# A change to a kernel

A Trainium2 kernel in raw Bass. Each change is traced through the code before it is run; then its result is given, and at the end why.

## The inputs

From the reference program:

~~~python
kernel_name = 'mk_flamingo_gated_d1_seqx_r2_3d3e7c'
~~~

The reference program's inputs, by name, type and shape:

~~~text
x: float32 [8, 224, 1024]
ctx_2048: float32 [8, 750, 1024]
g_xattn: float32 [1]
g_ffn: float32 [1]
L0_xattn_Wq: float32 [1024, 1024]
L0_xattn_Wk: float32 [1024, 1024]
L0_xattn_Wv: float32 [1024, 1024]
L0_ffn_w1: float32 [2816, 1024]
L0_ffn_w2: float32 [2816, 1024]
L0_ffn_w3: float32 [1024, 2816]
~~~

## The kernel

This version passes the check below. Parts that the changes do not touch are left out, as marked.

~~~python
from contextlib import ExitStack
import concourse.bass as bass
from concourse import mybir
ALU = mybir.AluOpType
ACT = mybir.ActivationFunctionType
AX_X = mybir.AxisListType.X
F32 = mybir.dt.float32
F32R = mybir.dt.float32r
F16 = mybir.dt.float16
BF16 = mybir.dt.bfloat16
P = 128
B, S, D = 8, 224, 1024
SK = 750
NH, DH = 32, 32
F = 2816
KC = D // P
TOK = B * S
NT = TOK // P
KT, KW = 6, 125
G, HG = 4, 8
GC = HG * DH
# ... lines 22 to 31 stand in the diff
CH = ((0, 512), (512, 512), (1024, 512), (1536, 256))
MP = 2 * P
NM = TOK // MP
WPAIRS = 3 * FJ // 2
LN_EPS, RMS_EPS, Q_EPS = 1e-5, 1e-6, 1e-8
SCALE = float(DH) ** -0.5
ROOT = float(DH) ** 0.5
LN128 = 4.852030263919617
def wait(eng, sem, n):
# ... lines 41 to 47 stand in the diff
    hid_d = nc.dram_tensor("hidden", [P, FJ, 2, TOK], F16, kind="Internal").ap()
    top = ExitStack()
    def sem(name):
        return top.enter_context(nc.semaphore(name))
    def sb(scope, name, shape, dt):
        return scope.enter_context(nc.sbuf_tensor(name, shape, dt))
    with top:
        ident = sb(top, "ident", [P, P], F32)
        identh = sb(top, "identh", [P, P], F16)
        ones = sb(top, "ones", [P, P], F32)
        mhalf = sb(top, "mhalf", [P, 16], F32)
        mone = sb(top, "mone", [P, HG], F32)
# ... lines 60 to 66 left out
        oraw = sb(top, "oraw", [P, 2, 2, HG, VW], F32)
        osum = sb(top, "osum", [P, HG, DH], F32)
        oinv = sb(top, "oinv", [P, HG], F32)
        oatt = sb(top, "oatt", [P, 2, 2, HG, DH], F32)
# ... lines 71 to 74 left out
        ps = top.enter_context(nc.psum_tensor("ps", [P, 8, 512], F32))
        def bank(b, dt=F32):
            v = ps[:, b, :]
            return v if dt == F32 else v.bitcast(dt)
# ... lines 79 to 82 left out
        pa = ExitStack()
        wqraw = sb(pa, "wqraw", [P, 4, D], F32)
        wqhi = sb(pa, "wqhi", [P, KC, D], F32R)
        wqlo = sb(pa, "wqlo", [P, KC, D], F32R)
        xraw = sb(pa, "xraw", [P, 2, D], F32)
        xn = sb(pa, "xn", [P, D], F32)
        xhi = sb(pa, "xhi", [P, 2, D], F32R)
# ... lines 90 to 97 stand in the diff
        xrs = sb(pa, "xrs", [P, 2, 1], F32)
        qss = sb(pa, "qss", [P, 16], F32)
        qms = sb(pa, "qms", [P, 16], F32)
        qrs = sb(pa, "qrs", [P, 16], F32)
        pa.close()
        pb = ExitStack()
        craw = sb(pb, "craw", [P, 3, KC, KW], F32)
        chi = sb(pb, "chi", [P, 2, KC, KW], F32R)
        clo = sb(pb, "clo", [P, 2, KC, KW], F32R)
        kst = sb(pb, "kst", [P, 2, HG, SK], F16)
        val = sb(pb, "val", [P, 2, KT, HG, VW], BF16)
        qT = sb(pb, "qT", [P, 2, HG, S], F16)
        pf = sb(pb, "pf", [P, 6, 2 * S], F32)
        phi = sb(pb, "phi", [P, 6, 2, S], F16)
# ... lines 112 to 122 stand in the diff
        def ln_slot_memory(scope, n):
            return (sb(scope, f"cx{n}", [LT, D], F32), sb(scope, f"ca{n}", [LT, D], F32),
                    sb(scope, f"cn{n}", [LT, 2, D], F16))
        ln_mem = {2: ln_slot_memory(top, 2), 3: ln_slot_memory(top, 3)}
        early = ExitStack()
        ln_mem[1] = ln_slot_memory(early, 1)
# ... lines 129 to 132 left out
        xnTh = sb(pc, "xnTh", [P, KC, TOK], F16)
        xnTl = sb(pc, "xnTl", [P, KC, TOK], F16)
        stage = sb(pc, "stage", [LT, 4, 2, D], F16)
# ... lines 136 to 140 left out
        hh = sb(pc, "hh", [P, 2, 2, 512], F16)
        pc.close()
        pd = ExitStack()
        hid1 = sb(pd, "hid1", [P, FJ, 2, MP], F16)
        x1b = sb(pd, "x1b", [P, 2, D], F32)
        sb(pd, "unused", [P, 2 * KC * TOK * 2 // 4 - FJ * MP - 2 * D], F32)
        hid = (sb(pd, "hid0", [P, FJ, 2, MP], F16), hid1)
# ... lines 148 to 156 left out
        xhi_ready = sem("xhi_ready"); xlo_ready = sem("xlo_ready")
        q_ready = sem("q_ready"); qsq_ready = sem("qsq_ready"); qss_ready = sem("qss_ready")
        qms_ready = sem("qms_ready"); qrs_ready = sem("qrs_ready"); qhat_ready = sem("qhat_ready")
        qhi_ready = sem("qhi_ready"); qlo_ready = sem("qlo_ready"); qT_ready = sem("qT_ready")
        qTa_ready = sem("qTa_ready"); qTb_ready = sem("qTb_ready")
        q_saved = [sem(f"q_saved{i}") for i in range(2)]
# ... lines 163 to 173 stand in the diff
        plo_ready = sem("plo_ready"); pv_done = sem("pv_done"); o_ready = sem("o_ready")
        pool_step = sem("pool_step"); att_ready = sem("att_ready")
        att_saved = [sem(f"att_saved{i}") for i in range(2)]
        gsum_ready = sem("gsum_ready"); gmat_ready = sem("gmat_ready")
        gall_ready = sem("gall_ready"); thr_step = sem("thr_step")
        lx_in = [sem(f"lx_in{i}") for i in range(4)]
# ... lines 180 to 197 left out
        def units(eng, unit, group=None):
            for u in range(U):
                if group and u % B == 0:
                    group(u // B)
                unit(u, u % 2, min(u, 2), u % B, u // B, u >= (G - 1) * B + LNLAG)
            unit(U, 0, U, None, None, False)
            unit(U + 1, 1, U + 1, None, None, False)
        def projects(k):
            return k < U
        def attends(k, r, lag):
            return (k >= 2 or (k == 1 and r >= lag)) and k <= U or (k == U + 1 and r < lag)
        def behind(k, t, n):
            if k == 0:
                return t >= n
            return k < U or (k == U and t < n)
        LN_FIRST = {10: 2, 11: 4, 12: 7, 13: 8}
        LN_SLOT = {10: 2, 11: 3, 12: 1, 13: 0, 14: 2, 15: 3}
        def ln_tiles(u, k, t, ln, stage):
            after = {"add": 0, "stats": 1, "norm": 2, "low": 2 if ln else 3}[stage]
            if ln:
                i = 2 * (u - (G - 1) * B - LNLAG)
                return [i + h for h in range(2) if t - 3 * h == after]
            return [i for i, n in LN_FIRST.items() if k >= U and n == (k - U) * KT + t - after]
# ... lines 221 to 229 left out
        def phase_b_over(eng):
            eng.wait_ge(pv_done, NQ * U)
            eng.wait_ge(o_ready, 8 * U)
# ... lines 233 to 235 left out
        def _(sp):
# ... lines 237 to 239 left out
            for kc in range(KC):
                if kc >= 4:
                    sp.wait_ge(wqlo_ready, kc - 3)
                sp.dma_start(wqraw[:, kc % 4, :], wq_d[:, kc, :]).then_inc(wq_in[kc % 4], 16)
            sp.dma_start(wkraw[:, :, :], wkv_d[0, :, :, :]).then_inc(wk_in, 16)
            def save_q(h, i, c):
# ... lines 246 to 253 stand in the diff
                    sp.dma_start(xraw[:, par, :], x_d[i + 2, :, :]).then_inc(x_in[par], 16)
                if not (isinstance(i, int) and i == 0):
                    save_q(2 * i - 2, i - 1, 0)
                    save_q(2 * i - 1, i - 1, 1)
            def load_ctx(T, slot, idx):
                wait(sp, clo_ready, T - 2)
# ... lines 260 to 263 left out
                load_ctx(t, t, t)
            for c in range(2):
                save_q(2 * NT - 2 + c, NT - 1, c)
            for c in range(2):
                sp.wait_ge(q_saved[c], 32 * NT)
# ... lines 269 to 277 stand in the diff
                    sp.dma_start(wraw[:, 1 - s, m, :], wffn_d[m * (FJ // 2) + j, :, s, :]).then_inc(w_in[s], 16)
            def ln_load(i):
                s, b = ln_slot(i), i // 2
                if ln_slot(i) == 0:
                    sp.wait_ge(wklo_ready, KC * G)
                else:
                    sp.wait_ge(kv_ready, KT * U)
                sp.wait_ge(att_saved[b % 2], 32 * (((G - 1) * B + b) // 2 + 1) - (16 if i == NL - 2 else 0))
                wait(sp, ln_saved[s], 32 * ln_uses(i))
                cx, ca, _ = ln_mem[s]
                sp.dma_start(cx[:, :], x_d.rearrange("i p d -> (i p) d")[i * LT:i * LT + LT, :]
                             ).then_inc(lx_in[s], 16)
                for g in range(G):
                    r0 = LT * (i % 2)
                    sp.dma_start(ca[:, GC * g:GC * g + GC], att_d[g * B + b, r0:r0 + LT, :]).then_inc(lx_in[s], 16)
            def ln_save(i):
                s = ln_slot(i)
                _, ca, cn = ln_mem[s]
# ... lines 296 to 311 stand in the diff
                            i = 2 * (b - LNLAG) + t // 4
                            if i:
                                ln_save(i - 1)
                            ln_load(i)
                        if t == 2:
                            if k >= 2:
                                sp.wait_ge(gsum_ready, u * 2 - 2)
# ... lines 319 to 328 stand in the diff
                    save_att(U - 2, 0)
# ... lines 330 to 336 stand in the diff
            def prefetch_w(g):
                sp.wait_ge(wklo_ready, KC * g)
                sp.dma_start(wkraw[:, :, :], wkv_d[g, :, :, :]).then_inc(wk_in, 16)
            for u in range(U):
                g = u // B
                unit_b(u, u % 2, min(u, 2), u % B, g, u >= (G - 1) * B + LNLAG)
                if u == 0 or (u % B == 1 and 0 < g < G - 1):
                    prefetch_w(g + 1)
            unit_b(U, 0, U, None, None, False)
            unit_b(U + 1, 1, U + 1, None, None, False)
# ... lines 347 to 355 left out
            save_att(U - 1, 1, (0,))
# ... lines 357 to 359 left out
            save_att(U - 1, 1, (1,))
# ... lines 361 to 372 left out
            def load_hid(m, par):
                sp.dma_start(hid[par][:, :, :, :], hid_d[:, :, :, bass.ds(m * MP, MP)]).then_inc(hid_in[par], 16)
            def save_hid(j, s, last=False):
                for c, (c0, n) in enumerate(CH):
# ... lines 377 to 382 left out
                    sp.dma_start(hid_d[:, j, :, c0:c0 + n], hh[:, c % 2, :, 0:n]).then_inc(hid_saved[c % 2], 16)
# ... lines 384 to 392 left out
            def load_x1(m, tt):
                sp.dma_start(x1b[:, tt, :], x1_d[bass.ds(m * MP + tt * P, P), :]).then_inc(x1_in[tt], 16)
            def save_out(m, tt):
                sp.wait_ge(ob_ready, m * 2 + tt + 1)
                sp.dma_start(out_d[bass.ds(m * MP + tt * P, P), :], ob[:, tt, :]).then_inc(out_saved[tt], 16)
            load_hid(1, 1)
            for tt in range(2):
                load_x1(0, tt)
            def step_d(m, par, more_x1, more_hid):
# ... lines 402 to 404 left out
                for tt in range(2):
                    save_out(m, tt)
                    if more_x1:
                        load_x1(m + 1, tt)
# ... lines 409 to 414 left out
            for tt in range(2):
                sp.wait_ge(out_saved[tt], 16 * NM)
        @block.gpsimd
        def _(pool):
            pool.memset(ident[:, :], 0.0).then_inc(pool_step, 1)
            pool.memset(identh[:, :], 0.0).then_inc(pool_step, 1)
# ... lines 421 to 424 left out
            pool.memset(rmseps[:, :], DH * RMS_EPS).then_inc(consts_ready, 1)
            pool.wait_ge(pool_step, 2)
            for m in (ident, identh):
# ... lines 428 to 453 left out
            def k_rstd(T):
                pool.wait_ge(kss_ready, T + 1)
                wait(pool, krs_ready, T)
                pool.tensor_tensor(kms[0:KW, :], kss[0:KW, :], rmseps[0:KW, 0:HG], ALU.add
                                   ).then_inc(kms_ready, 1)
                pool.wait_ge(kms_ready, T + 1)
                wait(pool, khat_ready, T)
                pool.tensor_tensor(krs[0:KW, :], kms[0:KW, :], mhalf[0:KW, 0:HG], ALU.pow
# ... lines 462 to 468 stand in the diff
                    pool.wait_ge(o_ready, a * 8 + 8)
                    wait(pool, att_saved[par], (a - par) * 16)
                wait(pool, att_ready, a * 2 + qt)
                pool.tensor_tensor(osum[0:n, :, :], o[:, :, 0:DH], o[:, :, 2 * DH:3 * DH], ALU.add
                                   ).then_inc(o_step, 1)
                pool.wait_ge(o_step, done + 1)
                pool.tensor_tensor(osum[0:n, :, :], osum[0:n, :, :], o[:, :, DH:2 * DH], ALU.add
                                   ).then_inc(o_step, 1)
                pool.tensor_tensor(oinv[0:n, :], o[:, :, 3 * DH], mone[0:n, :], ALU.pow).then_inc(o_step, 1)
                pool.wait_ge(o_step, done + 3)
                pool.tensor_tensor(oinv[0:n, :], oinv[0:n, :], tanhs[0:n, 0:1].to_broadcast([n, HG]), ALU.mult
                                   ).then_inc(o_step, 1)
                pool.wait_ge(o_step, done + 4)
                pool.tensor_tensor(oatt[0:n, par, qt, :, :], osum[0:n, :, :],
                                   oinv[0:n, :].unsqueeze(2).to_broadcast([n, HG, DH]), ALU.mult
                                   ).then_inc(att_ready, 1)
            def ln_add(i):
                s = ln_slot(i)
                cx, ca, _ = ln_mem[s]
# ... lines 488 to 496 left out
            def ln_low(i):
                cx, _, cn = ln_mem[ln_slot(i)]
                pool.wait_ge(cnh_ready, i + 1)
                pool.tensor_tensor(cn[:, 1, :], cx[:, :], cn[:, 0, :], ALU.subtract).then_inc(cnl_ready, 1)
            def unit_b(u, par, k, b, g, ln):
                for t in range(KT):
                    if behind(k, t, 1):
                        k_rstd(u * KT + (t - 1))
# ... lines 505 to 521 left out
        def _(act):
            act.wait_ge(gates_in, 16)
            act.activation(tanhs[:, :], gates[:, :], ACT.Tanh).then_inc(tanh_ready, 1)
            def x_high(i, par):
                act.wait_ge(xT_ready, i + 1)
                wait(act, q_ready, 2 * (i - 1))
                act.activation(xhi[:, par, :], ps[:, 0:2, :].rearrange("p b n -> p (b n)"), ACT.Copy
                               ).then_inc(xhi_ready, 1)
            x_high(0, 0)
            for kc in range(KC):
                act.wait_ge(wq_in[kc % 4], 16 * (kc // 4 + 1))
                act.activation(wqhi[:, kc, :], wqraw[:, kc % 4, :], ACT.Copy).then_inc(wqhi_ready, 1)
            def w_high(g, kcs=range(KC)):
                act.wait_ge(wk_in, g * 16 + 16)
                if g:
                    act.wait_ge(kv_ready, g * (B * KT))
                for kc in kcs:
                    act.activation(wkhi[:, kc, :], wkraw[:, kc, :], ACT.Copy).then_inc(wkhi_ready, 1)
            def half(h, c):
                b = 2 + c
                act.wait_ge(q_ready, h + 1)
                wait(act, qss_ready, h)
                act.activation(qsq[:, :, :], bank(b).rearrange("p (h d) -> p h d", d=DH), ACT.Square
                               ).then_inc(qsq_ready, 1)
# ... lines 546 to 559 stand in the diff
                for c in range(2):
                    h = 2 * i + c
                    half(h, c)
                    if not first:
                        half_out(h - 2, i - 1, c)
                    if c == 0 and (not last or last == NT - 2):
# ... lines 566 to 574 left out
            def ln_high(i):
                cx, _, cn = ln_mem[ln_slot(i)]
                act.wait_ge(cn_ready, i + 1)
                act.activation(cn[:, 0, :], cx[:, :], ACT.Copy).then_inc(cnh_ready, 1)
            def ctx_high(T, par, slot, use):
                act.wait_ge(ctx_in[slot], use)
                wait(act, kv_ready, T - 1)
                act.activation(chi[:, par, :, :], craw[:, slot, :, :], ACT.Copy).then_inc(chi_ready, 1)
# ... lines 583 to 586 left out
            def unit_b(u, par, k, b, g, ln):
                for r in range(NQ):
                    t, j = r // 4, r % 4
                    Tb = u * KT + (t - 1)
                    pt = (par * KT + t - 1) % 2
                    vt = (t - 1) % KT
                    vp = par if t >= 1 else 1 - par
                    def value_high():
                        wait(act, pv_done, (u - 1) * NQ - 2 if t == 1 else (u - 1) * NQ if t > 1
                             else (u - 2) * NQ)
                        act.activation(val[0:KW, vp, vt, :, DH:2 * DH],
                                       bank(pt)[0:KW, GC:2 * GC].rearrange("p (h d) -> p h d", d=DH),
                                       ACT.Copy).then_inc(v1_ready, 1)
                    if j == 0 and behind(k, t, 1):
                        act.wait_ge(kv_ready, Tb + 1)
                        wait(act, kss_ready, Tb)
                        act.activation(ksq[0:KW, :, :],
                                       bank(pt)[0:KW, 0:GC].rearrange("p (h d) -> p h d", d=DH), ACT.Square
# ... lines 605 to 607 left out
                    if j == 1 and projects(k):
                        tn = par * KT + t + 1
                        slot = tn % 3
                        uses = (u - par) * 32 + 16 * (tn // 3 + 1)
                        ctx_high(u * KT + (t + 1), tn % 2, slot, uses)
                    if j == 3 and behind(k, t, 1):
                        act.wait_ge(vres_ready, Tb + 1)
                        act.activation(val[0:KW, vp, vt, :, 2 * DH:3 * DH], vres[0:KW, :, :], ACT.Copy
# ... lines 616 to 634 stand in the diff
                        R = (u - 1) * NQ + e
                        act.wait_ge(p_ready, R + 1)
                        if not (k == 1 and e < 6):
                            act.wait_ge(pv_done, R - 5)
                        act.activation(phi[0:KW, e % 6, :, :],
                                       pf[0:KW, e % 6, :].rearrange("p (t n) -> p t n", t=2), ACT.Copy
                                       ).then_inc(phi_ready, 1)
                    if attends(k, r, SHIFT):
                        e = r - SHIFT
                        R = (u - 1) * NQ + e
                        act.wait_ge(s_ready, R + 1)
                        if not (k == 1 and e < 6):
                            act.wait_ge(plo_ready, R - 5)
                        act.activation(pf[0:KW, e % 6, :], bank(3 + e % 3)[0:KW, 0:2 * S], ACT.Exp,
# ... lines 649 to 656 left out
            def x_out(i):
                act.wait_ge(cnT_ready, i + 1)
                act.activation(xnTh[:, :, i * LT:i * LT + LT],
                               bank(4 + 2 * (i % 2), F16).rearrange("p (k n) -> p k n", n=P)[:, :, 0:LT],
                               ACT.Copy).then_inc(xnTh_ready, 1)
            def hidden(j, first):
                for c, (c0, n) in enumerate(CH):
# ... lines 664 to 671 left out
                    act.activation(sg[:, c % 2, 0:n], bank(c % 2)[:, 0:n], ACT.Sigmoid).then_inc(sg_ready, 1)
# ... lines 673 to 675 left out
                    act.activation(hh[:, c % 2, 0, 0:n], hf[:, c % 2, 0:n], ACT.Copy).then_inc(hh_ready, 1)
# ... lines 677 to 680 left out
        def _(dve):
# ... lines 682 to 689 left out
            def x_norm2(i, par):
                dve.wait_ge(xrs_ready, i + 1)
                wait(dve, xT_ready, i)
                dve.tensor_scalar(xn[:, :], xraw[:, par, :], bag[:, par, 0:1], xrs[:, par, :], ALU.subtract,
                                  ALU.mult).then_inc(xn_ready, 1)
            def x_low(i, par):
                dve.wait_ge(xhi_ready, i + 1)
                dve.tensor_tensor(xlo[:, par, :], ps[:, 0:2, :].rearrange("p b n -> p (b n)"),
                                  xhi[:, par, :].bitcast(F32), ALU.subtract).then_inc(xlo_ready, 1)
# ... lines 699 to 702 left out
            for kc in range(KC):
                dve.wait_ge(wqhi_ready, kc + 1)
                dve.tensor_tensor(wqlo[:, kc, :], wqraw[:, kc % 4, :], wqhi[:, kc, :].bitcast(F32),
                                  ALU.subtract).then_inc(wqlo_ready, 1)
            x_norm2(1, 1)
            def w_low(g, kcs=range(KC)):
                for kc in kcs:
                    dve.wait_ge(wkhi_ready, g * KC + (kc + 1))
                    dve.tensor_tensor(wklo[:, kc, :], wkraw[:, kc, :], wkhi[:, kc, :].bitcast(F32),
                                      ALU.subtract).then_inc(wklo_ready, 1)
# ... lines 713 to 715 left out
                dve.tensor_reduce(qss[:, :], qsq[:, :, :], AX_X, ALU.add).then_inc(qss_ready, 1)
            def half_norm(h, c):
                dve.wait_ge(qrs_ready, h + 1)
                wait(dve, qlo_ready, h)
                dve.scalar_tensor_tensor(out=qhat[:, :, :], in0=bank(2 + c).rearrange("p (h d) -> p h d", d=DH),
                                         scalar=ROOT, in1=qrs[:, :].unsqueeze(2).to_broadcast([P, 16, DH]),
# ... lines 722 to 735 stand in the diff
                for c in range(2):
                    h = 2 * i + c
                    half_sums(h)
                    if not (first and c == 0):
                        half_low(h - 1, 1 - c)
                    if not first:
# ... lines 742 to 757 left out
            dve.memset(val[:, :, :, :, 3 * DH:VW], 1.0).then_inc(v3_ready, 1)
# ... lines 759 to 767 left out
            def ln_norm(i):
                s = ln_slot(i)
                cx, ca, _ = ln_mem[s]
                dve.wait_ge(lrs_ready, i + 1)
                dve.tensor_scalar(cx[:, :], ca[:, :], cag[:, s, 0:1], crs[:, s, :], ALU.subtract, ALU.mult
                                  ).then_inc(cn_ready, 1)
            def ctx_low(T, par, slot):
                dve.wait_ge(chi_ready, T + 1)
                dve.tensor_tensor(clo[:, par, :, :], craw[:, slot, :, :], chi[:, par, :, :].bitcast(F32),
                                  ALU.subtract).then_inc(clo_ready, 1)
# ... lines 778 to 781 left out
            def quantise(j, pair, s, ms=range(3)):
                dve.wait_ge(w_in[s], pair * 48 + 48)
                for m in ms:
# ... lines 785 to 798 left out
                    dve.scalar_tensor_tensor(out=dst, in0=wraw[:, 1 - s, m, :], scalar=thr[:, 1, m:m + 1],
                                             in1=wneg[:, :], op0=ALU.is_gt, op1=ALU.subtract
# ... lines 801 to 805 left out
            def thresholds():
                dve.wait_ge(gall_ready, 1)
                dve.tensor_scalar(thr[:, 0, :], bank(0)[:, 0:3], 1.0 / (F * D), Q_EPS, ALU.mult, ALU.add
# ... lines 809 to 813 left out
            def unit_b(u, par, k, b, g, ln):
                for r in range(NQ):
                    t, j = r // 4, r % 4
                    Tb = u * KT + (t - 1)
                    pt = (par * KT + t - 1) % 2
                    vt = (t - 1) % KT
                    vp = par if t >= 1 else 1 - par
                    if k == U and r == 20:
                        weight_sums()
                    if k == U + 1 and r == 4:
                        thresholds()
                    if k == U + 1 and r == 6:
# ... lines 826 to 834 stand in the diff
                        dve.tensor_reduce(kss[0:KW, :], ksq[0:KW, :, :], AX_X, ALU.add).then_inc(kss_ready, 1)
                    if j == (2 if t == 1 else 1) and behind(k, t, 1):
                        dve.wait_ge(v1_ready, Tb + 1)
                        if k or t > 1:
                            dve.wait_ge(v3_ready, Tb + 1)
                        dve.tensor_tensor(vres[0:KW, :, :],
                                          bank(pt)[0:KW, GC:2 * GC].rearrange("p (h d) -> p h d", d=DH),
                                          val[0:KW, vp, vt, :, DH:2 * DH], ALU.subtract
                                          ).then_inc(vres_ready, 1)
                    if j == 1 and projects(k):
                        tn = par * KT + t + 1
                        ctx_low(u * KT + (t + 1), tn % 2, tn % 3)
                    if j == 2 and behind(k, t, 1):
                        dve.wait_ge(krs_ready, Tb + 1)
                        wait(dve, klo_ready, Tb)
                        dve.scalar_tensor_tensor(
                            out=khat[0:KW, :, :], in0=bank(pt)[0:KW, 0:GC].rearrange("p (h d) -> p h d", d=DH),
                            scalar=ROOT, in1=krs[0:KW, :].unsqueeze(2).to_broadcast([KW, HG, DH]),
                            op0=ALU.mult, op1=ALU.mult).then_inc(khat_ready, 1)
# ... lines 854 to 864 stand in the diff
                                          val[0:KW, vp, vt, :, 2 * DH:3 * DH], ALU.subtract
                                          ).then_inc(v3_ready, 1)
                    if r in (7, 15) and k <= U:
                        a = r // 8
                        if a == 0:
                            dve.wait_ge(gw_in[par], (u - par) * 8 + 16)
                        dve.tensor_reduce(gsum[:, bass.ds(u * 2 + a, 1)], gbuf[:, par, a, :], AX_X, ALU.add,
                                          apply_absolute_value=True).then_inc(gsum_ready, 1)
                    if attends(k, r, SHIFT + 1):
                        e = r - SHIFT - 1
                        dve.wait_ge(phi_ready, (u - 1) * NQ + e + 1)
                        dve.tensor_tensor(plo[0:KW, e % 6, :, :],
                                          pf[0:KW, e % 6, :].rearrange("p (t n) -> p t n", t=2),
                                          phi[0:KW, e % 6, :, :], ALU.subtract).then_inc(plo_ready, 1)
# ... lines 879 to 887 left out
            def x_out(i):
                dve.wait_ge(cnT_ready, i + 1)
                dve.tensor_copy(xnTl[:, :, i * LT:i * LT + LT],
                                bank(5 + 2 * (i % 2), F16).rearrange("p (k n) -> p k n", n=P)[:, :, 0:LT]
                                ).then_inc(xnTl_ready, 1)
            def hidden(j, first):
                for c, (c0, n) in enumerate(CH):
# ... lines 895 to 902 left out
                    dve.tensor_tensor(hf[:, c % 2, 0:n], bank(2 + c % 2)[:, 0:n], sg[:, c % 2, 0:n], ALU.mult
                                      ).then_inc(hf_ready, 1)
                    dve.wait_ge(hh_ready, m + 1)
                    dve.tensor_tensor(hh[:, c % 2, 1, 0:n], hf[:, c % 2, 0:n], hh[:, c % 2, 0, 0:n],
                                      ALU.subtract).then_inc(hl_ready, 1)
# ... lines 908 to 925 left out
            def result(m, par, first):
                for tt in range(2):
                    dve.wait_ge(y_ready, m * 2 + tt + 1)
                    dve.wait_ge(x1_in[tt], m * 16 + 16)
                    if not first:
                        dve.wait_ge(out_saved[tt], m * 16)
                    b0 = 4 * par + 2 * tt
                    dve.scalar_tensor_tensor(out=ob[:, tt, :], in0=ps[:, b0:b0 + 2, :].rearrange("p b n -> p (b n)"),
                                             scalar=tanhs[:, 1:2], in1=x1b[:, tt, :], op0=ALU.mult,
# ... lines 935 to 940 left out
        def _(pe):
            pe.wait_ge(consts_ready, 7)
            def x_transpose(i):
                pe.wait_ge(xn_ready, i + 1)
                wait(pe, xlo_ready, i)
                for kc in range(KC):
                    mm = pe.transpose(ps[:, kc // 4, (kc % 4) * P:(kc % 4) * P + P],
                                      xn[:, kc * P:kc * P + P], ident[:, :])
                mm.then_inc(xT_ready, 1)
            def q_half(h, i, par, c, first):
                pe.wait_ge(xlo_ready, i + 1)
                wait(pe, qhat_ready, h - 1)
                for kc in range(KC):
                    if first:
                        pe.wait_ge(wqlo_ready, kc + 1)
                    cols = slice(512 * c, 512 * c + 512)
                    for n, (a, w) in enumerate(((xhi, wqhi), (xhi, wqlo), (xlo, wqhi))):
                        mm = pe.matmul(bank(2 + c), a[:, par, kc * P:kc * P + P], w[:, kc, cols],
                                       start=(kc == 0 and n == 0), stop=(kc == KC - 1 and n == 2))
                mm.then_inc(q_ready, 1)
            def q_stack(h, c):
# ... lines 962 to 971 stand in the diff
                first = isinstance(i, int) and i == 0
                for c in range(2):
                    q_half(2 * i + c, i, par, c, first and c == 0)
                    if not first:
                        q_stack(2 * i - 2 + c, c)
# ... lines 977 to 983 left out
            def unit_b(u, par, k, b, g, ln):
                for r in range(NQ):
                    t, j = r // 4, r % 4
                    T = u * KT + t
                    pt = (par * KT + t) % 2
                    if k == U + 1 and r == 0:
                        pe.wait_ge(gmat_ready, 1)
                        pe.matmul(bank(0)[:, 0:3], ones[:, :], gmat[:, :], start=True, stop=True
                                  ).then_inc(gall_ready, 1)
                    if projects(k):
                        if j == 0:
                            pe.wait_ge(clo_ready, T + 1)
                            if k >= 1 or t >= 2:
                                wait(pe, khat_ready, T - 1)
                                wait(pe, vres_ready, T - 1)
                        for kc in (2 * j, 2 * j + 1):
                            if t == 0 and par == 0 and (k == 0 or not (isinstance(g, int) and g == 0)) and not ln:
                                pe.wait_ge(wklo_ready, g * KC + (kc + 1))
                            for n, (a, w) in enumerate(((chi, wkhi), (chi, wklo), (clo, wkhi))):
                                mm = pe.matmul(bank(pt)[0:KW, :], a[:, pt, kc, :], w[:, kc, :],
                                               start=(kc == 0 and n == 0), stop=(kc == KC - 1 and n == 2))
                        if j == 3:
                            mm.then_inc(kv_ready, 1)
                    if attends(k, r, SHIFT):
                        e = r - SHIFT
# ... lines 1009 to 1018 stand in the diff
                            kt = 2 * c + n
                            mm = pe.matmul(bank(3 + e % 3)[0:KW, S * n:S * n + S],
                                           kst[:, ap, hd, KW * kt:KW * kt + KW], qT[:, ap, hd, :],
                                           start=True, stop=True)
                        mm.then_inc(s_ready, 1)
                    if attends(k, r, SHIFT + LAG):
                        e = r - SHIFT - LAG
                        ap = 1 - par if e >= 0 else par
                        hd, c = (e % NQ) // 3, e % 3
                        R = (u - 1) * NQ + e
                        sl = e % 6
                        pair = hd // 2
                        if e == 0:
                            pe.wait_ge(v3_ready, u * KT + 1)
# ... lines 1033 to 1058 stand in the diff
            phase_b_over(pe)
            def xn_transpose(i):
                pe.wait_ge(stage_in[i % 4], 16 * (i // 4 + 1))
                wait(pe, xnTh_ready, i - 1)
                wait(pe, xnTl_ready, i - 1)
                for part in range(2):
                    for kc in range(KC):
                        mm = pe.transpose(bank(4 + 2 * (i % 2) + part, F16)[:, kc * P:kc * P + LT],
                                          stage[:, i % 4, part, kc * P:kc * P + P], identh[0:LT, 0:LT])
                mm.then_inc(cnT_ready, 1)
            for i in X_TRANSPOSED[0]:
                xn_transpose(i)
            def hidden(j, s, first):
# ... lines 1072 to 1074 left out
                for c, (c0, n) in enumerate(CH):
                    if first:
                        pe.wait_ge(xnTh_ready, -(-(c0 + n) // LT))
                        pe.wait_ge(xnTl_ready, -(-(c0 + n) // LT))
                    if not (first and c < 2):
                        pe.wait_ge(hf_ready, j * 4 + c - 1)
                    for m in range(2):
                        o = bank(2 * m + c % 2)[:, 0:n]
                        for kc in range(KC):
                            for part, xt in enumerate((xnTh, xnTl)):
                                mm = pe.matmul(o, w12q[:, s, m, kc, :], xt[:, kc, c0:c0 + n],
                                               start=(kc == 0 and part == 0), stop=(kc == KC - 1 and part == 1))
# ... lines 1087 to 1089 left out
                    mm.then_inc(h_ready, 1)
# ... lines 1091 to 1100 left out
            def result(m, par, first):
                pe.wait_ge(hid_in[par], (m - par) * 8 + 16)
                for tt in range(2):
                    if not first:
                        pe.wait_ge(ob_ready, m * 2 + tt - 3)
                    for c in range(2):
                        for j in range(FJ):
                            for part in range(2):
                                mm = pe.matmul(bank(4 * par + 2 * tt + c),
                                               hid[par][:, j, part, P * tt:P * tt + P],
                                               w3q[:, j, 512 * c:512 * c + 512],
                                               start=(j == 0 and part == 0), stop=(j == FJ - 1 and part == 1))
                    mm.then_inc(y_ready, 1)
# ... lines 1114 to 1119 left out
def kernel(x, ctx_2048, g_xattn, g_ffn, L0_xattn_Wq, L0_xattn_Wk, L0_xattn_Wv, L0_ffn_w1, L0_ffn_w2, L0_ffn_w3):
# ... lines 1121 to 1126 left out
    wkv = wkv.reshape(G, GC, 2, KC, P).transpose(0, 4, 3, 2, 1).reshape(G, P, KC, 512)
    w12 = [np.asarray(w).reshape(FJ, P, KC, P).transpose(0, 3, 2, 1).reshape(FJ, P, D)
           for w in (L0_ffn_w1, L0_ffn_w2)]
    w3 = np.asarray(L0_ffn_w3).T.reshape(FJ, P, D)
    wffn = np.stack([*w12, w3]).reshape(WPAIRS, 2, P, D).transpose(0, 2, 1, 3)
    arrays = {
        "in_x": c(np.asarray(x).reshape(NT, P, D)),
        "in_ctx": c(np.asarray(ctx_2048).reshape(B * KT, KW, KC, P).transpose(0, 3, 2, 1)),
# ... lines 1135 to 1140 left out
    args = [nc.dram_tensor(n, a.shape, F32, kind="ExternalInput").ap() for n, a in arrays.items()]
    out = nc.dram_tensor("out", (TOK, D), F32, kind="ExternalOutput").ap()
    flamingo_kernel(nc, *args, out)
    r = run_bass_kernel_spmd(nc, [arrays], core_ids=[0])
    return r.results[0]["out"].reshape(B, S, D)
~~~

## The check

Each version is built for the chip and then run in the instruction-level simulator with its race detector on. The run must end, and the outputs must be finite and agree with the reference within bounds. A version can fail by a data race, a semaphore race, a deadlock, NaN or inf, wrong values, a read of memory that it has not written, or a refusal by the build. The simulator fills memory that was never written with NaN and refuses most reads of bytes that still belong to an earlier tile.

## Change 1, to the kernel above

~~~diff
--- before.py
+++ after.py
@@ -22,10 +22,14 @@
 U = G * B
 NQ = 4 * KT
 VW = 3 * DH + 1
-SHIFT = 5
+SHIFT = 7
 LAG = 3
+OLAG = SHIFT + LAG + 6
+NP = HG // 2
+HD2 = 2 * DH
 LNLAG = 3
-QROWS = (P, S - P)
+QCOLS = (slice(0, P), slice(S - P, S))
+QSAVED = ((0, P), (2 * P - S, P))
 LT = 112
 NL = TOK // LT
 FJ = F // P
@@ -41,7 +45,7 @@
     if not isinstance(n, int) or n > 0:
         eng.wait_ge(sem, n)
 def flamingo_kernel(nc, x_d, ctx_d, wq_d, wkv_d, wffn_d, gates_d, out_d):
-    qst_d = nc.dram_tensor("q_stacks", [G, P, HG, TOK], F16, kind="Internal").ap()
+    qst_d = nc.dram_tensor("q_pairs", [G, NP, P, TOK], F16, kind="Internal").ap()
     att_d = nc.dram_tensor("attention", [U, S, GC], F32, kind="Internal").ap()
     cn_d = nc.dram_tensor("x1_normalised", [TOK, 2, D], F16, kind="Internal").ap()
     x1_d = nc.dram_tensor("x_after_attention", [TOK, D], F32, kind="Internal").ap()
@@ -90,8 +94,8 @@
         xlo = sb(pa, "xlo", [P, 2, D], F32R)
         qsq = sb(pa, "qsq", [P, 16, DH], F32)
         qhat = sb(pa, "qhat", [P, 16, DH], F32)
-        qnat = sb(pa, "qnat", [P, 2, 16, 4, DH], F16)
-        qTs = sb(pa, "qTs", [P, 2, 16, P], F16)
+        qnat = sb(pa, "qnat", [P, 2, 16, 2, DH], F16)
+        qTs = sb(pa, "qTs", [P, 2, 2 * NP, P], F16)
         bst = sb(pa, "bst", [P, 2, 6], F32)
         bag = sb(pa, "bag", [P, 2, 2], F32)
         vep = sb(pa, "vep", [P, 1], F32)
@@ -112,11 +116,12 @@
         plo = sb(pb, "plo", [P, 6, 2, S], F16)
         ksq = sb(pb, "ksq", [P, HG, DH], F32)
         khat = sb(pb, "khat", [P, HG, DH], F32)
-        knat = sb(pb, "knat", [P, 2, HG, 4, DH], F16)
+        knat = sb(pb, "knat", [P, 2, HG, 2, DH], F16)
         vres = sb(pb, "vres", [P, HG, DH], F32)
         kss = sb(pb, "kss", [P, HG], F32)
         kms = sb(pb, "kms", [P, HG], F32)
         krs = sb(pb, "krs", [P, HG], F32)
+        kpair = sb(pb, "kpair", [P, 2, NP, SK], F16)
         gbuf = sb(pb, "gbuf", [P, 2, 2, D], F32)
         pb.close()
         ab.close()
@@ -163,11 +168,12 @@
         wk_in = sem("wk_in"); wkhi_ready = sem("wkhi_ready"); wklo_ready = sem("wklo_ready")
         ctx_in = [sem(f"ctx_in{i}") for i in range(3)]
         q_in = [sem(f"q_in{i}") for i in range(2)]
+        kst_in = [sem(f"kst_in{i}") for i in range(2)]
         gw_in = [sem(f"gw_in{i}") for i in range(2)]
         chi_ready = sem("chi_ready"); clo_ready = sem("clo_ready"); kv_ready = sem("kv_ready")
         ksq_ready = sem("ksq_ready"); kss_ready = sem("kss_ready"); kms_ready = sem("kms_ready")
         krs_ready = sem("krs_ready"); khat_ready = sem("khat_ready"); khi_ready = sem("khi_ready")
-        klo_ready = sem("klo_ready"); kT_ready = sem("kT_ready"); kst_ready = sem("kst_ready")
+        klo_ready = sem("klo_ready"); kT_ready = sem("kT_ready"); kpair_ready = sem("kpair_ready")
         v1_ready = sem("v1_ready"); vres_ready = sem("vres_ready"); v2_ready = sem("v2_ready")
         v3_ready = sem("v3_ready")
         s_ready = sem("s_ready"); p_ready = sem("p_ready"); phi_ready = sem("phi_ready")
@@ -246,8 +252,8 @@
                 sp.wait_ge(qTa_ready, h + 1)
                 sp.wait_ge(qTb_ready, h + 1)
                 for g in range(2):
-                    sp.dma_start(qst_d[2 * c + g, :, :, bass.ds(i * P, P)],
-                                 qTs[:, c, HG * g:HG * g + HG, :]).then_inc(q_saved[c], 16)
+                    sp.dma_start(qst_d[2 * c + g, :, :, i * P:i * P + P].rearrange("p r t -> r p t"),
+                                 qTs[:, c, NP * g:NP * g + NP, :]).then_inc(q_saved[c], 16)
             def step_a(i, par, last):
                 if not last:
                     sp.wait_ge(xn_ready, i + 1)
@@ -269,9 +275,10 @@
             def save_att(a, par, qts=(0, 1)):
                 sp.wait_ge(att_ready, 2 * a + 1 + qts[-1])
                 for qt in qts:
-                    n = QROWS[qt]
-                    sp.dma_start(att_d[a, qt * P:qt * P + n, :],
-                                 oatt[0:n, par, qt, :, :].rearrange("p h d -> p (h d)")
+                    r0, r1 = QSAVED[qt]
+                    q0 = QCOLS[qt].start
+                    sp.dma_start(att_d[a, q0 + r0:q0 + r1, :],
+                                 oatt[r0:r1, par, qt, :, :].rearrange("p h d -> p (h d)")
                                  ).then_inc(att_saved[par], 16)
             def load_w(j, s):
                 for m in range(3):
@@ -296,16 +303,34 @@
                 sp.wait_ge(cnl_ready, i + 1)
                 sp.dma_start(x1_d[i * LT:i * LT + LT, :], ca[:, :]).then_inc(ln_saved[s], 16)
                 sp.dma_start(cn_d[i * LT:i * LT + LT, :, :], cn[:, :, :]).then_inc(ln_saved[s], 16)
+            def stack_k(v, part):
+                t0, t1 = ((0, 4), (4, KT))[part]
+                sp.wait_ge(kpair_ready, v * KT + t1)
+                if v >= 2:
+                    sp.wait_ge(s_ready, (v - 1) * NQ)
+                for i in range(2):
+                    for s in range(2):
+                        sp.dma_start(kst[HD2 * i:HD2 * i + HD2, v % 2, s:HG:2, KW * t0:KW * t1],
+                                     kpair[HD2 * s:HD2 * s + HD2, v % 2, :, KW * t0:KW * t1]
+                                     ).then_inc(kst_in[v % 2], 16)
             def unit_b(u, par, k, b, g, ln):
                 if projects(k):
                     for t in range(KT):
                         if k or t >= 3:
                             load_ctx(u * KT + t, (par * KT + t) % 3, b * KT + t)
+                        if t == 3 and k >= 1:
+                            stack_k(u - 1, 0)
+                        if t == KT - 1 and k >= 1:
+                            stack_k(u - 1, 1)
                         if t == KT - 1:
                             if k >= 2:
                                 sp.wait_ge(s_ready, (u - 1) * NQ)
-                            sp.dma_start(qT[:, par, :, :],
-                                         qst_d[g, :, :, bass.ds(b * S, S)]).then_inc(q_in[par], 16)
+                            for i in range(4):
+                                for s in range(2):
+                                    r0 = HD2 * s + DH * (i // 2)
+                                    sp.dma_start(qT[DH * i:DH * i + DH, par, s:HG:2, :],
+                                                 qst_d[g, :, r0:r0 + DH, b * S:b * S + S].rearrange("p r t -> r p t")
+                                                 ).then_inc(q_in[par], 16)
                         if t == 1 and k >= 2 and not (isinstance(u, int) and u == 2):
                             save_att(u - 3, 1 - par)
                         if ln and t in (1, 4):
@@ -319,10 +344,12 @@
                             sp.dma_start(gbuf[:, par, :, :], wffn_d[u, :, :, :]).then_inc(gw_in[par], 16)
                 if k == U:
                     load_ctx(U * KT, 0, 0)
+                    stack_k(U - 1, 0)
                     sp.wait_ge(gsum_ready, 2 * U - 2)
                     sp.dma_start(gbuf[:, 0, :, :], wffn_d[U, :, :, :]).then_inc(gw_in[0], 16)
                 if k == U:
                     save_att(U - 3, 1)
+                    stack_k(U - 1, 1)
                     for i in (10, 11):
                         ln_load(i)
                     ln_save(9)
@@ -330,7 +357,8 @@
                     for i in (12, 13):
                         ln_load(i)
                     sp.wait_ge(gsum_ready, 2 * WPAIRS)
-                    sp.wait_ge(kst_ready, KT * U)
+                    for i in range(2):
+                        sp.wait_ge(kst_in[i], 128 * (U // 2))
                     load_w(0, 0)
                     ln_save(10)
                     ln_save(11)
@@ -462,7 +490,7 @@
                                    ).then_inc(krs_ready, 1)
             o_step = sem("o_step")
             def attend_out(a, par, qt):
-                n = QROWS[qt]
+                n = P
                 o = oraw[0:n, par, qt, :, :]
                 done = a * 8 + 4 * qt
                 if qt == 0:
@@ -546,14 +574,12 @@
             def half_high(h, c):
                 act.wait_ge(qhat_ready, h + 1)
                 wait(act, qT_ready, h - 1)
-                act.activation(qnat[:, c, :, 0:4:2, :],
-                               qhat[:, :, :].unsqueeze(2).to_broadcast([P, 16, 2, DH]), ACT.Copy
-                               ).then_inc(qhi_ready, 1)
+                act.activation(qnat[:, c, :, 0, :], qhat[:, :, :], ACT.Copy).then_inc(qhi_ready, 1)
             def half_out(h, i, c):
                 act.wait_ge(qT_ready, h + 1)
                 if not isinstance(i, int) or i > 0:
                     act.wait_ge(q_saved[c], i * 32)
-                act.activation(qTs[:, c, 0:8, :], bank(4 + 2 * c, F16).rearrange("p (h n) -> p h n", n=P),
+                act.activation(qTs[:, c, 0:NP, :], bank(4 + 2 * c, F16).rearrange("p (h n) -> p h n", n=P)[:, 0:NP, :],
                                ACT.Copy).then_inc(qTa_ready, 1)
             def step_a(i, par, last):
                 first = isinstance(i, int) and i == 0
@@ -616,19 +642,17 @@
                                        ).then_inc(v2_ready, 1)
                         act.wait_ge(khat_ready, Tb + 1)
                         wait(act, kT_ready, Tb - 1)
-                        act.activation(knat[0:KW, pt, :, 0:2, :],
-                                       khat[0:KW, :, :].unsqueeze(2).to_broadcast([KW, HG, 2, DH]),
-                                       ACT.Copy).then_inc(khi_ready, 1)
-                    if r % 6 == 2 and attends(k, r, 14):
-                        w = (r - 14) // 6
+                        act.activation(knat[0:KW, pt, :, 0, :], khat[0:KW, :, :], ACT.Copy).then_inc(khi_ready, 1)
+                    if (r - OLAG) % 6 == 0 and attends(k, r, OLAG):
+                        w = (r - OLAG) // 6
                         pr, op = (w % 4), (par if w < 0 else 1 - par)
                         act.wait_ge(pv_done, (u - 1) * NQ + 6 * w + 6)
                         if w == 0:
                             wait(act, att_ready, (u - 2) * 2)
-                        for qt, n in enumerate(QROWS):
+                        for qt in range(2):
                             c0 = 2 * VW * qt
-                            act.activation(oraw[0:n, op, qt, 2 * pr:2 * pr + 2, :],
-                                           bank(6 + pr % 2)[0:n, c0:c0 + 2 * VW].rearrange(
+                            act.activation(oraw[:, op, qt, 2 * pr:2 * pr + 2, :],
+                                           bank(6 + pr % 2)[:, c0:c0 + 2 * VW].rearrange(
                                                "p (h d) -> p h d", d=VW), ACT.Copy).then_inc(o_ready, 1)
                     if attends(k, r, SHIFT + 1):
                         e = r - SHIFT - 1
@@ -722,14 +746,14 @@
                                          op0=ALU.mult, op1=ALU.mult).then_inc(qhat_ready, 1)
             def half_low(h, c):
                 dve.wait_ge(qhi_ready, h + 1)
-                dve.tensor_tensor(qnat[:, c, :, 1:4:2, :],
-                                  qhat[:, :, :].unsqueeze(2).to_broadcast([P, 16, 2, DH]),
-                                  qnat[:, c, :, 0:4:2, :], ALU.subtract).then_inc(qlo_ready, 1)
+                dve.tensor_tensor(qnat[:, c, :, 1, :], qhat[:, :, :], qnat[:, c, :, 0, :], ALU.subtract
+                                  ).then_inc(qlo_ready, 1)
             def half_out(h, i, c):
                 dve.wait_ge(qT_ready, h + 1)
                 if not isinstance(i, int) or i > 0:
                     dve.wait_ge(q_saved[c], i * 32)
-                dve.tensor_copy(qTs[:, c, 8:16, :], bank(5 + 2 * c, F16).rearrange("p (h n) -> p h n", n=P)
+                dve.tensor_copy(qTs[:, c, NP:2 * NP, :],
+                                bank(5 + 2 * c, F16).rearrange("p (h n) -> p h n", n=P)[:, 0:NP, :]
                                 ).then_inc(qTb_ready, 1)
             def step_a(i, par, last):
                 first = isinstance(i, int) and i == 0
@@ -826,9 +850,8 @@
                         quantise(0, 0, 0, (0, 1))
                     if j == 0 and behind(k, t, 2):
                         dve.wait_ge(khi_ready, Tb)
-                        dve.tensor_tensor(knat[0:KW, 1 - pt, :, 2:4, :],
-                                          khat[0:KW, :, :].unsqueeze(2).to_broadcast([KW, HG, 2, DH]),
-                                          knat[0:KW, 1 - pt, :, 0:2, :], ALU.subtract).then_inc(klo_ready, 1)
+                        dve.tensor_tensor(knat[0:KW, 1 - pt, :, 1, :], khat[0:KW, :, :],
+                                          knat[0:KW, 1 - pt, :, 0, :], ALU.subtract).then_inc(klo_ready, 1)
                     if j == 0 and behind(k, t, 1):
                         dve.wait_ge(ksq_ready, Tb + 1)
                         wait(dve, krs_ready, Tb)
@@ -854,11 +877,12 @@
                     if j == 2 and behind(k, t, 2):
                         tt = (t - 2) % KT
                         kp = par if t >= 2 else 1 - par
+                        v = u if t >= 2 else u - 1
                         dve.wait_ge(kT_ready, Tb)
-                        wait(dve, s_ready, (u - 1) * NQ if t >= 2 else (u - 2) * NQ)
-                        dve.tensor_copy(kst[:, kp, :, tt * KW:tt * KW + KW],
-                                        bank(2, F16).rearrange("p (h n) -> p h n", n=P)[:, :, 0:KW]
-                                        ).then_inc(kst_ready, 1)
+                        wait(dve, kst_in[kp], 128 * (v // 2))
+                        dve.tensor_copy(kpair[:, kp, :, tt * KW:tt * KW + KW],
+                                        bank(2, F16).rearrange("p (h n) -> p h n", n=P)[:, 0:NP, 0:KW]
+                                        ).then_inc(kpair_ready, 1)
                     if j == 3 and behind(k, t, 1):
                         dve.wait_ge(v2_ready, Tb + 1)
                         dve.tensor_tensor(val[0:KW, vp, vt, :, 0:DH], vres[0:KW, :, :],
@@ -962,10 +986,10 @@
                 pe.wait_ge(qlo_ready, h + 1)
                 wait(pe, qTa_ready, h - 1)
                 wait(pe, qTb_ready, h - 1)
-                for n in range(16):
-                    b = 4 + 2 * c + n // 8
-                    mm = pe.transpose(bank(b, F16)[:, (n % 8) * P:(n % 8) * P + P],
-                                      qnat[:, c, n, :, :].rearrange("p a d -> p (a d)"), identh[:, :])
+                for n in range(2 * NP):
+                    b = 4 + 2 * c + n // NP
+                    mm = pe.transpose(bank(b, F16)[:, (n % NP) * P:(n % NP) * P + P],
+                                      qnat[:, c, 2 * n:2 * n + 2, :, :].rearrange("p h a d -> p (h a d)"), identh[:, :])
                 mm.then_inc(qT_ready, 1)
             x_transpose(0)
             def step_a(i, par, last):
@@ -1009,10 +1033,10 @@
                         ap = 1 - par if e >= 0 else par
                         hd, c = (e % NQ) // 3, e % 3
                         R = (u - 1) * NQ + e
-                        if e in (0, 1, 2):
-                            pe.wait_ge(kst_ready, (u - 1) * KT + 2 * c + 2)
+                        if e in (0, 2):
+                            pe.wait_ge(kst_in[ap], 128 * ((u - 1) // 2) + 64 * (e // 2 + 1))
                         if e == 0:
-                            pe.wait_ge(q_in[ap], (u - 1 - ap) * 8 + 16)
+                            pe.wait_ge(q_in[ap], 128 * ((u - 1) // 2 + 1))
                         if not (k == 1 and e < 3):
                             pe.wait_ge(p_ready, R - 2)
                         for n in range(2):
@@ -1033,26 +1057,25 @@
                         if e % 6 == 0 and not (k == 1 and e < 12):
                             pe.wait_ge(o_ready, (u - 1) * 8 + 2 * (e // 6) - 2)
                         pe.wait_ge(plo_ready, R + 1)
-                        for qt, nq in enumerate(QROWS):
+                        for qt, q in enumerate(QCOLS):
                             c0 = 2 * VW * qt + VW * (hd % 2)
                             o = bank(6 + pair % 2)
                             for n in range(2):
                                 kt = 2 * c + n
-                                q = slice(P * qt, P * qt + nq)
-                                mm = pe.matmul(o[0:nq, c0:c0 + VW], phi[0:KW, sl, n, q], val[0:KW, ap, kt, hd, :],
+                                mm = pe.matmul(o[:, c0:c0 + VW], phi[0:KW, sl, n, q], val[0:KW, ap, kt, hd, :],
                                                start=(e % 6 == 0 and qt == 0 and n == 0), stop=False,
                                                skip_group_check=True)
-                                mm = pe.matmul(o[0:nq, c0 + DH:c0 + VW], plo[0:KW, sl, n, q],
+                                mm = pe.matmul(o[:, c0 + DH:c0 + VW], plo[0:KW, sl, n, q],
                                                val[0:KW, ap, kt, hd, DH:VW], start=False,
                                                stop=(e % 6 == 5 and n == 1), skip_group_check=True)
                         mm.then_inc(pv_done, 1)
                     if j == 1 and behind(k, t, 2):
                         pn = pt
                         pe.wait_ge(klo_ready, T - 1)
-                        wait(pe, kst_ready, T - 2)
-                        for h in range(HG):
+                        wait(pe, kpair_ready, T - 2)
+                        for h in range(NP):
                             mm = pe.transpose(bank(2, F16)[:, h * P:h * P + KW],
-                                              knat[0:KW, pn, h, :, :].rearrange("p a d -> p (a d)"),
+                                              knat[0:KW, pn, 2 * h:2 * h + 2, :, :].rearrange("p h a d -> p (h a d)"),
                                               identh[0:KW, 0:KW])
                         mm.then_inc(kT_ready, 1)
             units(pe, unit_b)
~~~

### Trace

1. Hunks, in order.
 - Constants: `SHIFT` goes 5 to 7, `OLAG` = 16, `NP` = 4, `HD2` = 64; `QROWS` becomes `QCOLS` (0:128, 96:224) and `QSAVED` (0:128, 32:128).
 - DRAM `qst_d` becomes [4, 4, 128, 1792].
 - `qnat`, `qTs` and `knat` halve; `kpair` is new; `kst_in[2]` and `kpair_ready` are new and `kst_ready` goes.
 - SP: `save_q` writes pairs, `save_att` uses new rows, `stack_k` is new, and `qT` is loaded by 8 DMAs.
 - The wait before `load_w(0, 0)` moves from `kst_ready` to `kst_in`.
 - Pool: `n = P`.
 - ACT: `qnat`, `qTs`, `knat` and `oraw` copies; the `oraw` copy moves to `OLAG`.
 - DVE: low parts, then the `kpair` copy from bank 2.
 - PE: pair transposes, new waits on `kst_in` and `q_in`, PV products over 128 columns.

2. Head layout of q. Transpose n takes `qnat[:, c, 2 * n:2 * n + 2, :, :]`, so row = 64s + 32a + d, with a = 0 high and 1 low. n = 0..3 lands in bank 4+2c and n = 4..7 in bank 5+2c. ACT copies 0:4 and DVE 4:8. Save g takes 4g:4g+4 into `qst_d[2 * c + g]`. On loading, i = 0,1 gives r0 = 64s and i = 2,3 gives r0 = 64s+32. `qT` therefore holds high, high, low, low for head 2p+s, and rows 0..127 are all written.

3. Head layout of k. `kpair` rows are 64s + (high, low). `stack_k` writes rows 64i..64i+63 of heads `s:HG:2`, so `kst` is high, low, high, low. The 128-row product gives all four cross terms, the same set as before. Values close.

4. Query rows. Does row 96..127 get saved twice or wrongly? Tile 1 has columns 96..223; `att_d[a, 128:224]` takes `oatt[32:128]`. Each row is saved once. The PV `start` remains only at e%6 == 0, qt 0, n 0. The Trainium skill's page on PSUM says this clears the bank over the written quadrants, and the other three column groups then overwrite where bits are clear. Every row read by `oraw[:, ...]` is written. Closed.

5. Does `OLAG` match? PV of e is at r = 10+e and group w ends at r = 15+6w, so the copy falls at r = 16+6w: r = 16, 22, then 4, 10. At r = 4, w = -2 waits `pv_done` (u-1)*24-6, which is e = 17 of unit u-2, the end of its group 2. At r = 10, w = -1 waits (u-1)*24. The last unit allows r < 16. PE at e = 0 needs `o_ready` (u-1)*8-2, given by ACT r = 4. Closed.

6. Space. `pb`: growth 12000 - 2048 = 9952 bytes, giving about 132.9 KB against about 122.9 KB for `pa`. The total with the left-out buffers cannot be formed. Aliasing: `kpair` falls over `xlo`, `qsq`, `qhat` and `qnat`. Its first write follows `kT_ready`, and PE increments that after its phase A transposes. `gbuf` is loaded after SP waits `q_saved[c], 32 * NT`. Closed by those lines.

7. `kpair` reuse. For v = 2, DVE waits `kst_in[0]` >= 128, both parts of v = 0. Unit v gives 4+4 DMAs of 16, total 128. Sixteen units per parity give 2048, the value of `128 * (U // 2)`. The `kst` overwrite for v waits `s_ready, (v - 1) * NQ`, so unit v-2 has been read. Closed.

8. `q_in`: 8 DMAs give 128, and PE waits 128*((u-1)//2+1), the full count. The next load on that parity waits `s_ready, (u - 1) * NQ`, after PE has passed the earlier wait. Closed.

9. Can PE's wait on `kst_in` be met by the wrong increments? PE waits in unit u, v = u-1: e = 0 (r = 7) for base+64, e = 2 (r = 9) for base+128. Part 0 supplies four DMAs over columns 0:500 and part 1 four over 500:750, all on `kst_in[v % 2]`. Take u = 1, v = 0: PE waits 64 at r = 7 and 128 at r = 9.
 SP issues part 0 once `kpair_ready` >= 4, then `load_ctx` for t = 4 and 5, whose printed wait is `clo_ready, T - 2` = 8 and 9, then part 1 once `kpair_ready` >= 6. The count 6 comes from DVE r = 6 after PE's transposes at r = 5. `clo_ready` 9 comes from DVE r = 5. Neither waits for part 0 to land, nor for PE's wait at r = 7.

10. Does anything else on SP hold part 1 back? For u = 1, `save_att` is skipped, the `gsum_ready` wait needs k >= 2, and `ln` is false. `stack_k` itself has no wait on `kst_in`, and `s_ready` is waited only for v >= 2. So all eight DMAs can be in flight before PE passes 64. The value 64 can be three completions of part 0 plus one of part 1, or a mixture of partial counts. The skill's DMA page says completion is not FIFO per issuing engine and that two DMAs in flight on one semaphore can pass such a wait early. PE would then read `kst` columns 0:250 that have not landed. The wait for 128 at e = 2 is sound; the wait for 64 is not.

11. For a middle trip, u = 16, v = 15: base 128*7 = 896, thresholds 960 and 1024. Part 1 waits `kpair_ready` 96, again DVE r = 6 before PE r = 7. `s_ready` (v-1)*24 = 336 is also earlier than r = 7. At the end, k = U issues parts 0 and 1 with a `gsum_ready` wait and a save between them, neither of which observes part 0. The same gap recurs.

12. Does the larger `SHIFT` close a cycle? `value_high` at t = 1 waits `pv_done` (u-1)*24-2, PV of e = 21, now at PE r = 7. That needs ACT's `phi` at r = 5. The condition calling `value_high` is left out. A call at r = 6 is free; a call at r = 5 would block from u = 2 if it stood ahead of that `phi`. DVE reads `v1_ready` at r = 6 for t = 1, which fits either. No verdict rests on this.

13. PE e = 0 at r = 7 also needs `p_ready` R-2, from ACT r = 4, and part 0, available from DVE r = 22 of the unit before. e = 2 needs `kpair` at DVE r = 6. Where `ln` is false, these do not cycle.

14. Weighing: layout, counts and reuse hold. The partial wait at base+64 on a semaphore that unordered part 1 increments share is present from unit 1 on and shown by printed lines. It would be met before the possible cycle of step 12, which begins at u = 2. The expected failure is a semaphore race on `kst_in`. The stale read of `kst` is its consequence.

Verdict before the run: it fails with a semaphore race (chance of passing: 17 in 100).

### Result

The version failed with a semaphore race.

~~~text
SemaphoreRace: SP (I-246) increments semaphore 139:kst_in0 from 64 to 80 and is not ordered after PE (I-20642)'s wait for it >= 64, which can be met by SP (I-237) (incremented it to 16), SP (I-238) (incremented it to 32), SP (I-239) (incremented it to 48), SP (I-240) (incremented it to 64) and also by SP (I-238) (incremented it to 32), SP (I-239) (incremented it to 48), SP (I-240) (incremented it to 64) and this update: on hardware the wait may pass after either.
~~~

## Trying a fix

Steps 9 and 10 found it: SP's I-246, a part 1 increment, can stand in for I-237 in PE's wait for 64 on `kst_in0`. Each part needs its own semaphore per parity. Waiting for 128 at e = 0 could close a cycle through `v1_ready`.

~~~diff
--- before.py
+++ after.py
@@ -169,5 +169,5 @@
         ctx_in = [sem(f"ctx_in{i}") for i in range(3)]
         q_in = [sem(f"q_in{i}") for i in range(2)]
-        kst_in = [sem(f"kst_in{i}") for i in range(2)]
+        kst_in = [[sem(f"kst_in{j}_{i}") for i in range(2)] for j in range(2)]
         gw_in = [sem(f"gw_in{i}") for i in range(2)]
         chi_ready = sem("chi_ready"); clo_ready = sem("clo_ready"); kv_ready = sem("kv_ready")
@@ -313,5 +313,5 @@
                         sp.dma_start(kst[HD2 * i:HD2 * i + HD2, v % 2, s:HG:2, KW * t0:KW * t1],
                                      kpair[HD2 * s:HD2 * s + HD2, v % 2, :, KW * t0:KW * t1]
-                                     ).then_inc(kst_in[v % 2], 16)
+                                     ).then_inc(kst_in[part][v % 2], 16)
             def unit_b(u, par, k, b, g, ln):
                 if projects(k):
@@ -321,5 +321,5 @@
                         if t == 3 and k >= 1:
                             stack_k(u - 1, 0)
-                        if t == KT - 1 and k >= 1:
+                        if t == KT - 2 and k >= 1:
                             stack_k(u - 1, 1)
                         if t == KT - 1:
@@ -359,5 +359,6 @@
                     sp.wait_ge(gsum_ready, 2 * WPAIRS)
                     for i in range(2):
-                        sp.wait_ge(kst_in[i], 128 * (U // 2))
+                        sp.wait_ge(kst_in[0][i], 64 * (U // 2))
+                        sp.wait_ge(kst_in[1][i], 64 * (U // 2))
                     load_w(0, 0)
                     ln_save(10)
@@ -880,5 +881,5 @@
                         v = u if t >= 2 else u - 1
                         dve.wait_ge(kT_ready, Tb)
-                        wait(dve, kst_in[kp], 128 * (v // 2))
+                        wait(dve, kst_in[tt // 4][kp], 64 * (v // 2))
                         dve.tensor_copy(kpair[:, kp, :, tt * KW:tt * KW + KW],
                                         bank(2, F16).rearrange("p (h n) -> p h n", n=P)[:, 0:NP, 0:KW]
@@ -1035,5 +1036,5 @@
                         R = (u - 1) * NQ + e
                         if e in (0, 2):
-                            pe.wait_ge(kst_in[ap], 128 * ((u - 1) // 2) + 64 * (e // 2 + 1))
+                            pe.wait_ge(kst_in[e // 2][ap], 64 * ((u - 1) // 2 + 1))
                         if e == 0:
                             pe.wait_ge(q_in[ap], 128 * ((u - 1) // 2 + 1))
~~~

Every wait on `kst_in` now counts whole parts; the next increments follow it through `kpair_ready` or `s_ready`. Part 1 also moves to t = 4, ahead of `ln_save(i - 1)`: that save likely needs ACT and Pool work behind PE's e = 2, which needs part 1. `load_ctx` for t = 5 then waits for DVE r = 6 but serves ACT r = 17. Two more semaphores and the left-out lines remain risks; passing is likelier than not. Chance of passing: 77 in 100.

The patched version passed the check.

The pass confirms that a semaphore per part and parity cures the fault in the simulator; the patched version was not run on a chip. PE still waits for part 0 alone at e = 0, so the split of the change stays. Moving part 1 to t = 4 was never run alone, and its reason rests on left-out lines. It also puts `load_ctx` for t = 5 behind part 1's `kpair_ready` wait.

## Why change 1 failed

The Trainium skill's DMA page gives the rule: completion is not FIFO per issuing engine, and DMAs in flight on one semaphore can fill a count early. A partial count names a part only if the later part's increments are ordered after the wait, or after the increments that the wait counted.

Before the change DVE copied straight into `kst`, and its in-order copies raised `kst_ready`. A chip could read `kst` rows not yet landed (not run).

The trace in hindsight. The forecast was right, and steps 9 and 10 decided it; their numbers for u = 1 recount. Step 11 is wrong that the gap recurs at u = 16. From u = 2 to U - 1, `value_high` at t = 1 waits `pv_done` for PE's r = 7, behind the wait for the partial count. DVE's r = 6 waits `v1_ready` before its `kpair` copy, so part 1 is ordered after PE's wait. At u = 1 that `pv_done` count is -2 and `wait` emits nothing; at k = U, `behind(k, t, 1)` is false at t = 1. The gap is open in those two units, so "present from unit 1 on" in step 14 is too wide.

Step 12 left open a cycle from u = 2; the patched version keeps `SHIFT` and the left-out lines, so that doubt closes as no deadlock in the simulator. The pass also clears there the layout, row, copy and `q_in` conclusions of steps 2 to 5 and 8, and the space that step 6 could not total. It clears the reuse of step 7 only with the patched waits, which count each part on its own semaphore.

To carry over. When one group of DMAs is split into parts that a consumer awaits separately, check that every increment of a later part on the same semaphore is ordered after the wait for the partial count, or after the increments which that wait counts; otherwise that count does not name the part.
